# A change to a kernel

A Trainium2 kernel in raw Bass. Each change is traced through the code before it is run; then its result is given, and at the end why.

## The inputs

From the reference program:

~~~python
kernel_name = 'mk_gps_d1_gnn_r8_240d61'
~~~

The reference program's inputs, by name, type and shape:

~~~text
x: float32 [12500, 256]
src: int32 [212500]
dst: int32 [212500]
edge_weight: float32 [212500]
L0_gnn_W_l: float32 [256, 256]
L0_gnn_b_l: float32 [256]
L0_gnn_W_r: float32 [256, 256]
L0_mix_wq: float32 [256, 256]
L0_mix_bq: float32 [256]
L0_mix_wk: float32 [256, 256]
L0_mix_bk: float32 [256]
L0_mix_wv: float32 [256, 256]
L0_mix_bv: float32 [256]
L0_mix_wo: float32 [256, 256]
L0_mix_bo: float32 [256]
L0_ffn_Wr: float32 [256, 8]
L0_ffn_br: float32 [8]
L0_ffn_W1: float32 [8, 256, 512]
L0_ffn_b1: float32 [8, 512]
L0_ffn_W2: float32 [8, 512, 256]
L0_ffn_b2: float32 [8, 256]
L0_ffn_gamma: float32 [256]
L0_ffn_beta: float32 [256]
~~~

## The kernel

This version passes the check below. Parts that the changes do not touch are left out, as marked.

~~~python
import math
from contextlib import ExitStack
import concourse.bass as bass
from concourse import mybir
F32 = mybir.dt.float32
F16 = mybir.dt.float16
F32R = mybir.dt.float32r
I32 = mybir.dt.int32
ALU = mybir.AluOpType
ACT = mybir.ActivationFunctionType
AX = mybir.AxisListType
P = 128
EPS = 1e-5
def wait(eng, sem, value):
    if not (isinstance(value, int) and value <= 0):
        eng.wait_ge(sem, value)
def build_layer(nc, x, src, dst, W_l, b_l, W_r, wq, bq, wk, bk, wv, bv, wo, bo,
                Wr, br, W1, b1, W2, b2, gamma, beta, out):
    N, D = x.shape
    E = src.shape[0]
    NE, _, F = W1.shape
    C = D // P
# ... lines 23 to 25 left out
    QT = 4
    QR = QT * P
    NQ = N // QR
    TAIL = N - NQ * QR
    TAILS = [min(P, TAIL - P * s) for s in range(math.ceil(TAIL / P))]
    BN = 2 * P
    NB = math.ceil(N / BN)
# ... lines 33 to 36 left out
    TCOLS = NB * TB
    BATCH = [(0, 4), (4, 8), (8, 13), (13, 17), (17, 21), (21, 25), (25, 30), (30, 34)]
    NBT = len(BATCH)
    SLOTS = TB // 2
# ... lines 41 to 46 stand in the diff
    KEY_QUADS = [3 - b % 2 for b in range(DELAY)]
    KEYS_OF = [list(range(sum(KEY_QUADS[:b]), sum(KEY_QUADS[:b + 1]))) for b in range(DELAY)]
    assert sum(KEY_QUADS) == NQ + 1
    PARTS = 2
    XS = 2048.0
    RING = 12992
# ... lines 53 to 55 left out
    RUNS = [(k, k + LO.count(LO[k])) for k in range(TB) if k == 0 or LO[k] != LO[k - 1]]
# ... lines 57 to 59 left out
    assert all(len(set(LO[k0:k1])) == 1 for k0, k1 in BATCH)
    CAP = float(math.ceil(N * 1.25 / NE))
    GW = D + 4
    GT = math.ceil(N / P)
    assert TAIL > 0 and len(TAILS) == 2 and NQ % 2 == 0 and NB % 2 == 1 and BN * (NB - 1) == NQ * QR
# ... lines 65 to 68 left out
    with ExitStack() as ctx:
        def sb(name, shape, dtype=F32):
            return ctx.enter_context(nc.sbuf_tensor(name, shape, dtype))
        def sem(name):
            return ctx.enter_context(nc.semaphore(name))
        YT = NB * C * BN - (BN - TAIL)
        yT = sb("yT", [P, YT])
        with nc.sbuf_tensor("mats", [P, 6 * C * D], F32) as mats, nc.sbuf_tensor("edges", [P, 2 * TCOLS], F32) as edges, \
                nc.sbuf_tensor("ring", [P, RING], F32) as ring:
            pass
        W1_lo_t = sb("W1_lo_t", [P, 2 * C * F], F32R)
        sb("rest_of_mats", [P, 6 * C * D - 2 * C * F])
        W2_lo_t = sb("W2_lo_t", [P, NF * D], F32R)
        sb("rest_of_edges", [P, 2 * TCOLS - NF * D])
        HS = 4
        PART_WORDS = 2 * C * F + NF * D + 4 * C * QR + 2 * HS * QR
        parts = sb("parts", [P, PART_WORDS], F32R)
        sb("rest_of_ring", [P, RING - PART_WORDS])
        ohh = sb("ohh", [P, SLOTS * WIN], F16)
        work = sb("work", [P, 9 * 512])
        blo_b, gamma_b, beta_b = sb("blo_b", [P, 2 * D]), sb("gamma_b", [P, D]), sb("beta_b", [P, D])
        M_s, KS_s = sb("M_s", [P, C, D]), sb("KS_s", [P, C, P])
        Wr_s = sb("Wr_s", [P, C, NE])
        bq_c, bq1_c = sb("bq_c", [P, C]), sb("bq1_c", [P, C])
        br_r = sb("br_r", [1, NE])
        ident, ones = sb("ident", [P, P]), sb("ones", [P, P])
        minus_h = sb("minus_h", [P, P], F16)
        iota_f = sb("iota_f", [P, WIN + STRIP])
        rstd_a, nmr_a = sb("rstd_a", [P, (NQ + 1) * QT]), sb("nmr_a", [P, (NQ + 1) * QT])
        ysum = sb("ysum", [P, C, NB])
        flag = sb("flag", [1, 1], I32)
        cntp = sb("cntp", [P, 1])
        idxb = sb("idxb", [P, 2 * TB], I32)
        mv, bst = sb("mv", [P, 2 * QT, 2]), sb("bst", [P, 2 * QT, 6])
        rstd2, nmr2 = sb("rstd2", [P, QT]), sb("nmr2", [P, QT])
        cnts = sb("cnts", [P, 2])
        idx = edges[:, 0:TCOLS].bitcast(I32)
# ... lines 106 to 111 left out
        msgs = ring[:, 0:MSGS].bitcast(F16).rearrange("p (k r) -> p k r", r=SLOT)
        strips = ring[:, MSGS:MSGS + KEPT * SW].rearrange("p (n d) -> p n d", d=SW)
        assert MSGS + KEPT * SW <= RING
        oh = ohh[:, :].rearrange("p (k w) -> p k w", w=WIN)
        at = {"yT": DELAY * C * BN, "ring": 0}
        def early(n, whole="yT"):
# ... lines 118 to 124 stand in the diff
        kb1 = [early(2 * D) for _ in range(2)]
        ek = [early(2 * D) for _ in range(2)]
        phi = early(QT * D).rearrange("p (s d) -> p s d", d=D)
        kx_s = early(C * KXW).rearrange("p (c d) -> p c d", c=C)
        kxT = early(C * D).rearrange("p (c d) -> p c d", c=C)
        ks_r = early(D)[0:1, :]
        kvT = early(C * P).rearrange("p (c d) -> p c d", c=C)
        inside = [early(TCOLS) for _ in range(2)]
        raw = inside[0][:, 0:NCH * P].bitcast(I32).rearrange("p (c e) -> p c e", e=P)
        rawf = inside[1][:, 0:NCH * P].rearrange("p (c e) -> p c e", e=P)
        offs = early(TCOLS, "ring").bitcast(I32)
        b1k_b = early(D)
        bv_r = early(D)[0:1, :]
        mask = early(P)
        warm = early(1)
        iota_i = early(WIN, "ring").bitcast(I32)
        zeros = early(GW, "ring")
        wraw = [early(C * D).rearrange("p (c d) -> p c d", c=C) for _ in range(2)]
        g_parts = early(PARTS * D // 2, "ring").bitcast(F16)
        g_row = early(GW, "ring")
        g_src = early(1, "ring").bitcast(I32)
        g_dst = early(1, "ring")
        g_dsts = early(P, "ring")
        g_same = early(P, "ring")
        g_before = early(P, "ring")
        g_later = early(P, "ring")
        g_dup, g_pad, g_dup2, g_gap, g_dump = (early(1, "ring") for _ in range(5))
        g_dump_i, g_to = early(1, "ring").bitcast(I32), early(1, "ring").bitcast(I32)
        g_sum = early(GW, "ring")
        g_back = early(GW, "ring")
        g_cnt = early(1, "ring")
        g_mean = early(D, "ring")
        g_out = early(PARTS * D // 2, "ring").bitcast(F16)
        g_node_i, g_node = early(NB, "ring").bitcast(I32), early(NB, "ring")
        g_p, g_ra, g_rb = (early(1, "ring") for _ in range(3))
        assert at["yT"] <= YT and at["ring"] <= RING
        xr0, xn2, xT2, pq, qb, aggS, rl, x1, yr = (work[:, n * 512:(n + 1) * 512] for n in range(9))
        XR1 = MSGS + KEPT * SW
        xr = [xr0, ring[:, XR1:XR1 + 2 * D]]
        assert XR1 + 2 * D <= RING
        late_at = [0, PART_WORDS]
        def late(n, dtype=F32):
            k = 0 if dtype == F32R else 1
            late_at[k] += n
            return (parts, ring)[k][:, late_at[k] - n:late_at[k]]
# ... lines 170 to 176 left out
        y_hi, y_lo = ([late(C * QR, F32R).rearrange("p (c t) -> p c t", c=C) for _ in range(2)] for _ in range(2))
        h_hi, h_lo = ([late(QR, F32R) for _ in range(HS)] for _ in range(2))
        h_full = [late(QR), M_s[:, :, :].rearrange("p c d -> p (c d)")]
        rt = late(16 * NE)[0:1, :].rearrange("a (r n) -> a r n", n=NE)
        ysr, mean_c, gate_b = (late(C) for _ in range(3))
        gates, pick = late(2)[0:1, :], late(2)[0:1, :].bitcast(I32)
        b1_c = late(2 * FC).rearrange("p (e f) -> p e f", e=2)
        assert late_at[0] == PART_WORDS and late_at[1] <= RING
        z = [t.rearrange("p (s d) -> p s d", d=D)
             for t in (mats[:, 2 * C * F:2 * C * F + QT * D], edges[:, NF * D:NF * D + QT * D])]
# ... lines 187 to 189 left out
        y_in = [work[:, u * QT * D:(u + 1) * QT * D].rearrange("p (s d) -> p s d", d=D) for u in range(2)]
        x1_in = [work[:, (2 + u) * QT * D:(3 + u) * QT * D].rearrange("p (s d) -> p s d", d=D) for u in range(2)]
        pa = ctx.enter_context(nc.psum_tensor("pa", [P, 2, 512], F32))
        pc = ctx.enter_context(nc.psum_tensor("pc", [P, 2, 512], F32))
# ... lines 194 to 200 stand in the diff
            xr_loaded0 xr_loaded1 xn2_ready xt2_turned xt2_ready q_made eq_made phq_made nrm_made nrm_eps nrm_rec qhat_made
            cnt_max cnt_rec based o_made rl_made x1_made d_rstd d_stats
            y_made yt_turned yt_ready x1_stored y_stored
            route_step route_exp logits_made ysum_made mean_made picked gates_made gates_spread gates_taken
# ... lines 205 to 213 left out
        def quad_io(eng, table, tile, q, signal, store):
            if isinstance(q, int) and q == NQ:
                pairs = [(tile[0:n, t, :], table[q * QR + t * P:q * QR + t * P + n, :]) for t, n in enumerate(TAILS)]
            else:
                pairs = [(tile[:, :, :], quad_rows(table, q))]
            for a, b in pairs:
                (eng.dma_start(b, a) if store else eng.dma_start(a, b)).then_inc(signal, 16)
        def quad_dmas(q, u):
            if isinstance(q, int) and q == NQ:
                return 16 * (NQ // 2 + len(TAILS))
            return (q - u) * 8 + 16
        def block_io(eng, table, tile, d, signal, store):
            t3 = tile.rearrange("p (s d) -> p s d", d=D)
            if isinstance(d, int) and d == NB - 1:
                pairs = [(t3[0:n, t, :], table[d * BN + t * P:d * BN + t * P + n, :]) for t, n in enumerate(TAILS)]
            else:
                pairs = [(t3, table[bass.ds(d * BN, BN), :].rearrange("(s p) d -> p s d", p=P))]
            for a, b in pairs:
# ... lines 232 to 239 stand in the diff
            return TABLE[n] if n <= NQ else n - NQ - 1
        def stores_before(n):
            return 16 * (n // XB) + (16 if n % XB == 0 and n > 0 else 0)
        def table_stored(eng):
            for m in range(XB):
                eng.wait_ge(s[f"xn_stored{m}"], stores_before(m + XB * len(range(m, NQ + 1, XB))))
# ... lines 246 to 277 left out
            if isinstance(b, int) and b == NB - 1:
                return 16 * ((k1 - k0) * b + len(batch_tiles(b, q)))
            return 16 * (k1 - k0) * (b + 1)
        def is_int(v, n):
# ... lines 282 to 293 stand in the diff
        ROUTE_EXP = (3, 7, 21)
        W_LOADS, B_LOADS = 16 * 6, 16 * 7
        NG = math.ceil(NCH / 4)
        def hbank(f):
            return (pa if f % 4 < 2 else pc)[:, f % 2, :]
        def y_quad(part, q):
            at = q * 2 * C * BN
            if is_int(q, NQ):
                return [(part[:, c, 0:TAIL], yT[:, at + c * BN:at + c * BN + TAIL]) for c in range(C)]
            return [(part.rearrange("p c (b t) -> p b c t", b=2),
                     yT[:, bass.ds(at, 2 * C * BN)].rearrange("p (b c t) -> p b c t", b=2, c=C))]
# ... lines 305 to 319 left out
        while reached < BN:
            k = LO.index(max(lo for lo in LO if lo <= reached))
            COVER.append((k, reached, min(LO[k] + WIN, BN) - reached))
            assert 0 < COVER[-1][2] <= P and (reached >= TAIL or k < LAST)
# ... lines 324 to 326 left out
        def general_pool(pool):
# ... lines 328 to 335 left out
            with pool.Fori(0, ET) as t:
                pool.wait_ge(s["g_src_set"], t + 1)
                pool.sem_inc(s["waits_taken"], 1)
# ... lines 339 to 343 left out
                pool.sem_inc(s["waits_taken"], 1)
                pool.indirect_dma_start(out=sum_rows[:, :], out_offset=bass.IndirectOffsetOnAxis(ap=g_to, axis=0),
                                        in_=g_sum, in_offset=None, compute_op=ALU.add).then_inc(s["g_added"], 16)
# ... lines 347 to 358 left out
            pool.sem_inc(s["g_done"], 1)
# ... lines 360 to 366 left out
        def general_dve(dve):
# ... lines 368 to 374 left out
            with dve.Fori(0, ET) as t:
                V.tensor_tensor(g_dst, rel[:, bass.ds(t, 1)], offs[:, bass.ds(t, 1)], ALU.add)
# ... lines 377 to 383 left out
                V.tensor_tensor(g_row[:, 0:D], g_parts[:, 0:D], g_parts[:, D:2 * D], ALU.add)\
                    .then_inc(s["g_row_made"], 1)
                V.tensor_tensor(g_before, g_same, g_later, ALU.mult)
# ... lines 387 to 393 left out
                V.scalar_tensor_tensor(out=g_to, in0=g_gap, scalar=g_dup2, in1=g_dst, op0=ALU.mult, op1=ALU.add)\
# ... lines 395 to 398 left out
            with dve.Fori(0, GT) as t:
# ... lines 400 to 404 left out
                V.tensor_scalar(g_mean, g_back[:, 0:D], g_cnt, None, ALU.mult).then_inc(s["g_mean_step"], 1)
# ... lines 406 to 418 left out
            V.tensor_scalar(g_p, g_dump, float(GT * P), None, ALU.subtract)
            V.tensor_copy(g_node, g_node_i).then_inc(s["g_index"], 1)
            dve.wait_ge(s["g_index"], 1)
            for i, (k, node, n) in enumerate(COVER):
                V.tensor_scalar(idx3[:, :, k], g_node, float(node), N - 1.0, ALU.add, ALU.min)
                V.tensor_scalar(g_ra, g_p, float(n), None, ALU.is_lt)
                V.tensor_scalar(g_rb, g_p, node - LO[k] + 1.0, None, ALU.add).then_inc(s["g_index"], 1)
                dve.wait_ge(s["g_index"], 4 * i + 2)
                V.tensor_tensor(g_rb, g_rb, g_ra, ALU.mult).then_inc(s["g_index"], 1)
                dve.wait_ge(s["g_index"], 4 * i + 3)
                V.tensor_scalar(g_rb, g_rb, -1.0, None, ALU.add).then_inc(s["g_index"], 1)
# ... lines 430 to 436 left out
        def _(sp):
            def edge_list(lst):
                full, rest = (NCH - 1) * P, ET - (NCH - 1) * P
                sp.dma_start(raw[:, 0:NCH - 1, :], lst[0:full * P].rearrange("(c p e) -> p c e", p=P, e=P))\
                    .then_inc(s["raw_loaded"], 16)
                sp.dma_start(raw[0:rest - 1, NCH - 1, :], lst[full * P:(ET - 1) * P].rearrange("(p e) -> p e", e=P))\
                    .then_inc(s["raw_loaded"], 16)
# ... lines 444 to 454 stand in the diff
            for t, v in ((blo_b[:, 0:D], b_l), (blo_b[:, D:2 * D], bo), (gamma_b, gamma), (beta_b, beta)):
                sp.dma_start(t[:, :], v.partition_broadcast(P)).then_inc(s["biases_loaded"], 16)
            for t, v in ((bv_r, bv), (br_r, br)):
                sp.dma_start(t[:, :], v.rearrange("(a n) -> a n", a=1)).then_inc(s["biases_loaded"], 16)
            sp.dma_start(bq_c[:, :], bq.rearrange("(c p) -> p c", p=P), allow_slow_non_contiguous=True)\
                .then_inc(s["biases_loaded"], 16)
# ... lines 461 to 467 stand in the diff
                    sp.wait_ge(s["raw_padded"], 2)
                    edge_list(src)
            store_parts(NQ)
            if_general(sp, general_sp)
# ... lines 472 to 474 left out
            for kq in range(NQ + 1 - XB):
                sp.wait_ge(s["xn_ready"], NQ + kq + 2)
                load_x(NQ + 1 + XB + kq)
# ... lines 478 to 490 left out
            for n, e in enumerate(chosen):
# ... lines 492 to 499 left out
            for n, e in enumerate(chosen):
# ... lines 501 to 504 left out
            def stage5(q, u):
                if is_int(q, 0):
                    for v in range(2):
                        quad_io(sp, y_rows, y_in[v], v, s[f"yin_loaded{v}"], False)
                        quad_io(sp, x1_rows, x1_in[v], v, s[f"yin_loaded{v}"], False)
                sp.wait_ge(s["fin_made"], q + 1)
                quad_io(sp, out, x1_in[u], q, s[f"out_stored{u}"], True)
                if not (isinstance(q, int) and q + 2 > NQ):
                    quad_io(sp, y_rows, y_in[u], q + 2, s[f"yin_loaded{u}"], False)
                    sp.wait_ge(s[f"out_stored{u}"], quad_dmas(q, u))
                    quad_io(sp, x1_rows, x1_in[u], q + 2, s[f"yin_loaded{u}"], False)
# ... lines 516 to 519 left out
        def _(pool):
# ... lines 521 to 523 left out
            pool.affine_select(out=ident[:, :], in_=ident[:, :], compare_op=ALU.not_equal, fill=1.0, base=0,
                               pattern=[[-1, P]], channel_multiplier=1).then_inc(s["ident_set"], 1)
            for k0, k1 in RUNS:
                pool.iota(offs[:, :].rearrange("p (b k) -> p b k", k=TB)[:, :, k0:k1], pattern=[[BN, NB], [0, k1 - k0]],
# ... lines 528 to 533 stand in the diff
                if is_int(b, NB):
                    return
                for q in range(NBT):
                    if not batch_tiles(b, q):
                        continue
                    pool.wait_ge(s["idx_ready"], NBT * b + q + 1)
                    wait(pool, s["batch_used"], NBT * b + q - AHEAD + 1)
                    pool.sem_inc(s["waits_taken"], 1)
# ... lines 542 to 548 left out
        def _(act):
            def tiles_of(q):
                return list(enumerate(TAILS)) if q == NQ else [(t, P) for t in range(QT)]
            def normalise(n):
                q = quad_of(n)
                act.wait_ge(s["p1_stats"], GROUP_OF[n] + 1)
# ... lines 555 to 561 stand in the diff
                act.wait_ge(s["xn_ready"], n + 1)
                act.wait_ge(s["half_ready"], n + 1)
                if n >= XB:
                    act.wait_ge(s[f"xn_stored{n % XB}"], stores_before(n))
                for v, r in whole(quad_of(n)):
                    ins = nc.scalar.activation(xp[n % XB][0:r, v, 0:D], xnb[n % XB][0:r, v, 0:D], ACT.Copy)
                ins.then_inc(s["hi_made"], 1)
            def second_part(n):
                act.wait_ge(s["lo_left"], n + 1)
                for h, v, r in halves(quad_of(n)):
                    ins = nc.scalar.activation(xp[n % XB][0:r, v, D:2 * D],
                                               pair(pd[:, 2 * (n % 2) + h, :])[0:r, 0:v.stop - v.start, :], ACT.Copy)
                ins.then_inc(s["lo_made"], 1)
            def key_rows(kq):
                if kq > NQ:
                    return
# ... lines 578 to 588 stand in the diff
                act.wait_ge(s["xt_turned"], kq + 1)
                w = TAIL if kq == NQ else QR
                nc.scalar.activation(xTb[kq % 2][:, :, 0:w], pd[:, 0:2, 0:w], ACT.Copy).then_inc(s["xt_made"], 1)
            def exp_keys(kq):
# ... lines 593 to 617 left out
            def block_tiles(d):
                return list(enumerate(TAILS)) if is_int(d, NB - 1) else [(0, P), (1, P)]
            def block_xn(b, u):
                act.wait_ge(s[f"xr_loaded{u}"], xr_dmas(b, u))
                wait(act, s["based"], b)
                for t, n in block_tiles(b):
                    col = b * 2 + t
                    ins = nc.scalar.activation(xn2[0:n, t * D:(t + 1) * D], xr[u][0:n, t * D:(t + 1) * D], ACT.Identity,
                                               bias=nmr_a[0:n, bass.ds(col, 1)], scale=rstd_a[0:n, bass.ds(col, 1)])
# ... lines 627 to 642 left out
            def block_queries(b):
                act.wait_ge(s["q_made"], b + 1)
                wait(act, s["qhat_made"], b)
# ... lines 646 to 649 left out
                for c in range(C):
                    ins = nc.scalar.activation(qb[:, c * BN:(c + 1) * BN], pd[:, 1, c * BN:(c + 1) * BN],
                                               ACT.Identity, bias=bq1_c[:, c:c + 1])
                ins.then_inc(s["eq_made"], 1)
            def rectified(d):
                act.wait_ge(s["o_made"], d + 1)
                wait(act, s["x1_made"], d)
                nc.scalar.activation(pair(rl), pd[:, 2:4, 0:D], ACT.Relu).then_inc(s["rl_made"], 1)
            def block_y(d):
                act.wait_ge(s["d_stats"], d + 1)
                wait(act, s["y_stored"], 16 * d)
                wait(act, s["yt_turned"], d)
                for t, n in block_tiles(d):
                    ins = nc.scalar.activation(yr[0:n, t * D:(t + 1) * D], x1[0:n, t * D:(t + 1) * D], ACT.Identity,
                                               bias=nmr2[0:n, t:t + 1], scale=rstd2[0:n, t:t + 1])
                ins.then_inc(s["y_made"], 1)
            def block_yT(d):
                act.wait_ge(s["yt_turned"], d + 1)
                w = TAIL if is_int(d, NB - 1) else BN
                for c in range(C):
                    ins = nc.scalar.activation(yT[:, bass.ds(d * C * BN + c * BN, w)], pd[:, 1, c * BN:c * BN + w],
# ... lines 671 to 698 left out
            def copy_sums(d):
                act.wait_ge(s["agg_taken"], d + 1)
                wait(act, s["o_made"], d)
                nc.scalar.activation(aggS, yT[:, d * C * BN:(d + 1) * C * BN], ACT.Copy).then_inc(s["agg_copied"], 1)
# ... lines 703 to 774 left out
            def hidden(q, f):
                w = TAIL if is_int(q, NQ) else QR
                act.wait_ge(s["h_made"], NF * q + f + 1)
                wait(act, s["hl_made"], NF * q + f - 1)
# ... lines 779 to 781 left out
                if f == HS - 1:
                    wait(act, s["o5_made"], 2 * q)
                else:
                    wait(act, s["l2_done"], l2_chunks(q, f - HS))
# ... lines 786 to 792 left out
            def normalise_z(q, u):
                act.wait_ge(s["f_stats"], q + 1)
                for t, n in (enumerate(TAILS) if is_int(q, NQ) else [(t, P) for t in range(QT)]):
                    ins = nc.scalar.activation(z[u][0:n, t, :], z[u][0:n, t, :], ACT.Identity,
# ... lines 797 to 808 left out
        def _(pe):
            mm = nc.tensor.matmul
            def key_tiles(kq, pr):
                return (list(enumerate(TAILS)) if kq == NQ else [(t, P) for t in range(QT)])[2 * pr:2 * pr + 2]
            def turn_rows(kq):
                pe.wait_ge(s["xn_ready"], NQ + kq + 2)
                if kq == 0:
                    pe.wait_ge(s["lo_made"], NQ + 1)
                for pr in range(2):
                    for t, n in key_tiles(kq, pr):
                        for c in range(C):
                            ins = nc.tensor.transpose(pd[:, c, t * P:t * P + n], xnb[kq % 2][0:n, t, c * P:(c + 1) * P],
                                                      ident[0:n, 0:n])
                ins.then_inc(s["xt_turned"], 1)
            def keys(kq, pr, b):
                if not key_tiles(kq, pr):
                    return
                if pr == 0:
                    pe.wait_ge(s["xt_made"], kq + 1)
                else:
                    wait(pe, s["agg_taken"], b if kq > KEYS_OF[b][0] else b - 1)
# ... lines 830 to 834 left out
            def add_keys(kq, pr):
# ... lines 836 to 838 left out
                for t, n in key_tiles(kq, pr):
                    for c in range(C):
                        ins = mm(pc[:, c, 0:KXW], phi[0:n, t, c * P:(c + 1) * P], xnb[kq % 2][0:n, t, :],
                                 start=kq == 0 and t == 0, stop=kq == NQ and t == len(TAILS) - 1)
                if pr == 1 or kq == NQ:
                    ins.then_inc(s["kx_done"], 1)
            def turn_list(n, groups):
                pe.wait_ge(s["raw_float"], n + 1)
                for g in groups:
                    wait(pe, s["raw_taken"], NG * n + g - 1)
# ... lines 849 to 854 left out
            def low_parts(g):
                for n in TABLE_GROUPS[g]:
                    pe.wait_ge(s["hi_made"], n + 1)
                    wait(pe, s["lo_made"], n - 1)
                    for h, v, r in halves(quad_of(n)):
                        o = pair(pd[:, 2 * (n % 2) + h, :])[0:r, 0:v.stop - v.start, :]
                        mm(o, ident[0:r, 0:r], xnb[n % XB][0:r, v, 0:D], start=True, stop=False)
                        ins = mm(o, minus_h[0:r, 0:r], xp[n % XB][0:r, v, 0:D], start=False, stop=True)
                    ins.then_inc(s["lo_left"], 1)
# ... lines 864 to 877 left out
            for g in range(len(TABLE_GROUPS)):
# ... lines 879 to 909 left out
            def turn_xn(d):
                pe.wait_ge(s["xn2_ready"], d + 1)
                wait(pe, s["nrm_eps"], d)
                for h in range(2):
                    n = TAILS[h] if is_int(d, NB - 1) else P
# ... lines 915 to 918 left out
            def queries(d, o):
                pe.wait_ge(s["xt2_ready"], d + 1)
                wait(pe, s["yt_ready"], d - 1)
# ... lines 922 to 934 left out
            def product(a, w, at, d, h, last=False):
                for c in range(C):
                    ins = mm(pd[:, 2 + h, at:at + D], a[:, c * BN + h * P:c * BN + (h + 1) * P], w[:, c, :],
                             start=False, stop=last and c == C - 1, skip_group_check=True)
                return ins
            def base(d, h, u):
                if is_int(d, 0):
                    pe.wait_ge(s["m_taken"], 1)
                wait(pe, s["x1_made"], d)
# ... lines 944 to 948 left out
                n = TAILS[h] if is_int(d, NB - 1) else P
# ... lines 950 to 969 left out
            def turn_y(d):
# ... lines 971 to 973 left out
                for h in range(2):
                    n = TAILS[h] if is_int(d, NB - 1) else P
# ... lines 976 to 979 left out
            def turn_sums(d, u, to):
                pe.wait_ge(s["strips_scaled"], d + 1)
                wait(pe, s["agg_taken"], d)
# ... lines 983 to 1006 left out
            def key_work(b, k, u):
                for j, kq in enumerate(KEYS_OF[b]):
# ... lines 1009 to 1045 left out
            def stage3(b, u):
# ... lines 1047 to 1055 left out
                for q in range(NBT):
                    ks = batch_tiles(b, q)
                    for k in ks:
# ... lines 1059 to 1071 left out
                        if begins:
                            wait(pe, s["strip_taken"], NS * b + t)
# ... lines 1074 to 1092 left out
            def layer1(q, u, f):
# ... lines 1094 to 1099 left out
                wait(pe, s["h_act"], NF * q + f - 3)
# ... lines 1101 to 1105 left out
            def layer2(q, u, f):
# ... lines 1107 to 1109 left out
                if f == 0:
                    wait(pe, s["z_made"], 2 * q - 2)
                tiles = list(enumerate(TAILS)) if is_int(q, NQ) else [(t, P) for t in range(QT)]
# ... lines 1113 to 1135 left out
        def _(dve):
            V = nc.vector
            V.memset(minus1[:, :], -1.0)
            dve.wait_ge(s["ident_set"], 2)
# ... lines 1140 to 1145 stand in the diff
            for u in range(2):
                V.memset(xnb[u][:, :, D:KXW], 1.0)
            V.memset(ones[:, :], 1.0).then_inc(s["mask_step"], 1)
            dve.wait_ge(s["mask_step"], 1)
# ... lines 1150 to 1153 left out
            def row_stats(tiles, r, done, value, rs, nm, fill=(), factor=1.0):
                wait(dve, s[done], value - 1)
                for t, (v, n) in enumerate(tiles):
                    ins = V.bn_stats(bst[0:n, t, :], v)
                ins.then_inc(s[r], 1)
                dve.wait_ge(s[r], STATS_STEPS * (value - 1) + 1)
                dve.sem_inc(s["waits_taken"], 1)
                for t, (v, n) in enumerate(tiles):
                    ins = V.bn_aggr(mv[0:n, t, :], bst[0:n, t, :])
                ins.then_inc(s[r], 1)
                dve.wait_ge(s[r], STATS_STEPS * (value - 1) + 2)
                k = len(tiles)
                v, h, ys, yi = nv[:, 0:k], nh[:, 0:k], rs, ny[:, 0:k]
                chain, count = [STATS_STEPS * (value - 1) + 2], [0]
                def then(ins):
                    chain[0] = chain[0] + 1
                    count[0] += 1
                    ins.then_inc(s[r], 1)
                    for at_step, work in fill:
                        if at_step == count[0]:
                            work()
                    dve.wait_ge(s[r], chain[0])
                then(V.tensor_scalar(v, mv[:, 0:k, 1], EPS, factor ** -2, ALU.add, ALU.mult))
                then(V.tensor_scalar(h.bitcast(I32), v.bitcast(I32), 1, None, ALU.logical_shift_right))
                then(V.tensor_scalar(yi.bitcast(I32), h.bitcast(I32), -1.0, float(0x5F3759DF), ALU.mult, ALU.add))
                for n in range(NEWTON):
                    then(V.tensor_tensor(h, yi, yi, ALU.mult))
                    then(V.scalar_tensor_tensor(out=h, in0=h, scalar=-0.5, in1=v, op0=ALU.mult, op1=ALU.mult))
                    then(V.scalar_tensor_tensor(out=ys if n == NEWTON - 1 else yi, in0=h, scalar=1.5, in1=yi,
                                                op0=ALU.add, op1=ALU.mult))
                V.scalar_tensor_tensor(out=nm, in0=mv[:, 0:k, 0], scalar=-1.0, in1=rs, op0=ALU.mult, op1=ALU.mult)\
                    .then_inc(s[done], 1)
            def add_bias(q, pr):
                if pr == 0:
                    wait(dve, s["phi_made"], 2 * q)
# ... lines 1189 to 1191 left out
                V.tensor_tensor(pair(kb1[pr]), pair(pd[:, 2 + pr, :]), bc(b1k_b[:, :], 2), ALU.add)\
                    .then_inc(s["kb_made"], 1)
            def feature(q, pr):
                if pr == 1 and q == NQ:
                    return
                dve.wait_ge(s["ek_made"], 2 * q + pr + 1)
# ... lines 1198 to 1211 stand in the diff
                    dve.wait_ge(s["p1_stats"], g + 1)
# ... lines 1213 to 1219 stand in the diff
                dve.wait_ge(s["raw_loaded"], 48 * (n + 1))
                V.tensor_copy(rawf, raw).then_inc(s["raw_float"], 1)
                if n == 0:
# ... lines 1223 to 1236 left out
            def lists(g):
# ... lines 1238 to 1245 left out
                if g == 8:
# ... lines 1247 to 1249 left out
                    V.tensor_scalar(bq1_c[:, :], bq_c[:, :], 1.0, None, ALU.add)
# ... lines 1251 to 1253 left out
                if g == 9:
                    dve.wait_ge(s["mask_step"], 2)
                    V.scalar_tensor_tensor(out=inside[1], in0=rel, scalar=WIN - 1.0, in1=inside[0], op0=ALU.is_le,
                                           op1=ALU.mult).then_inc(s["mask_step"], 1)
                if g == 10:
                    dve.wait_ge(s["mask_step"], 3)
                    V.tensor_reduce(cntp[:, :], inside[1], AX.X, ALU.add).then_inc(s["flag_sum"], 1)
                if g == 12:
                    dve.wait_ge(s["flag_added"], 1)
                    V.tensor_scalar(flag[:, :], pa[0:1, 0, 0:1], float(E), None, ALU.is_lt).then_inc(s["flag_set"], 1)
            dve.wait_ge(s["iota_set"], 1)
            V.tensor_copy(iota_f[:, WIN:WIN + STRIP], iota_i[:, 0:STRIP])
# ... lines 1266 to 1273 stand in the diff
            dve.wait_ge(s["p1_stats"], len(TABLE_GROUPS))
            dve.wait_ge(s["xn_ready"], NQ + 1)
            V.tensor_scalar(rstd_a[:, 0:GT], rstd_a[:, 0:GT], 1.0 / XS, None, ALU.mult)
            V.tensor_scalar(nmr_a[:, 0:GT], nmr_a[:, 0:GT], 1.0 / XS, None, ALU.mult).then_inc(s["rows_unscaled"], 1)
# ... lines 1278 to 1282 left out
            def key_matrices():
# ... lines 1284 to 1287 left out
                for c in range(C):
                    V.tensor_scalar(KS_s[:, c, :], mask, kx_s[:, c, D:D + 1], None, ALU.mult)
# ... lines 1290 to 1293 left out
                V.tensor_tensor(kvT, pair(pd[:, 2, 0:C * P]), bc(mask, 2), ALU.mult).then_inc(s["kv_taken"], 1)
# ... lines 1295 to 1297 left out
            def one_hots(b, q):
# ... lines 1299 to 1301 left out
                wait(dve, s["batch_used"], NBT * b + q - NBT // 2 + 1)
# ... lines 1303 to 1308 left out
            def join_strips(d, u):
# ... lines 1310 to 1313 left out
                V.tensor_tensor(own[low, :, 0:D + 1], own[low, :, 0:D + 1], strips[low, NS * u:NS * u + 3:2, 0:D + 1], ALU.add)\
                    .then_inc(s["halves_added"], 1)
                for g in range(1 if last else 2):
                    V.tensor_tensor(own[high, g, 0:D + 1], own[high, g, 0:D + 1],
                                    strips[high, (NS * u + 2 * g + 2) % KEPT, 0:D + 1], ALU.add)\
                        .then_inc(s["halves_added"], 1)
                dve.wait_ge(s["halves_added"], 3 * d + (2 if last else 3))
                V.tensor_scalar(cnts[:, :], own[:, :, D], 1.0, XS, ALU.max, ALU.mult).then_inc(s["cnt_max"], 1)
# ... lines 1322 to 1324 left out
            def take_sums(d):
                wait(dve, s["o_made"], d)
                wait(dve, s["x1_made"], d)
                dve.wait_ge(s["agg_made"], d + 1)
                V.tensor_copy(aggS, pc[:, 1, :]).then_inc(s["agg_taken"], 1)
            def middle(d):
                dve.wait_ge(s["rl_made"], d + 1)
                wait(dve, s["x1_stored"], 16 * d)
                wait(dve, s["y_made"], d)
                V.tensor_tensor(pair(x1), pair(rl), pd[:, 2:4, D:2 * D], ALU.add).then_inc(s["x1_made"], 1)
            def middle_stats(d):
                dve.wait_ge(s["x1_made"], d + 1)
                rows = TAILS if is_int(d, NB - 1) else [P, P]
                row_stats([(x1[0:n, t * D:(t + 1) * D], n) for t, n in enumerate(rows)],
# ... lines 1339 to 1343 left out
            def normalise_queries(b):
                dve.wait_ge(s["nrm_made"], b + 1)
                V.tensor_scalar(qb, pd[:, 0, :], 1e-6, None, ALU.add).then_inc(s["nrm_eps"], 1)
# ... lines 1347 to 1349 left out
                V.tensor_tensor(pq, pq, qb, ALU.mult).then_inc(s["qhat_made"], 1)
# ... lines 1351 to 1371 left out
            def keep_sums(d, turned):
                dve.wait_ge(s["agg_made"], d + 1)
                V.tensor_copy(yT[:, d * C * BN:(d + 1) * C * BN], turned).then_inc(s["agg_taken"], 1)
# ... lines 1375 to 1433 left out
            V.tensor_reduce(ysr[:, :], ysum[:, :, :], AX.X, ALU.add).then_inc(s["ysum_made"], 1)
            dve.wait_ge(s["ysum_made"], 1)
            V.tensor_scalar(mean_c[:, :], ysr[:, :], 1.0 / N, None, ALU.mult).then_inc(s["mean_made"], 1)
            V.tensor_copy(rt[:, R_IO, :], iota_f[0:1, 0:NE])
            steps = [0]
            def step(ins):
                steps[0] += 1
                ins.then_inc(s["route_step"], 1)
                dve.wait_ge(s["route_step"], steps[0])
            def row(n, w=NE, at=0):
                return rt[:, n, at:at + w]
            dve.wait_ge(s["logits_made"], 1)
            step(V.tensor_tensor(row(R_LG), pd[0:1, 0, 0:NE], br_r[:, :], ALU.add))
            step(V.tensor_reduce(row(R_MX1, 1), row(R_LG), AX.X, ALU.max))
            step(V.tensor_scalar(row(R_MX1, 1), row(R_MX1, 1), -1.0, None, ALU.mult))
            assert steps[0] == ROUTE_EXP[0]
            dve.wait_ge(s["route_exp"], 1)
            step(V.reciprocal(row(R_S1, 1), row(R_S1, 1)))
            step(V.tensor_scalar(row(R_RW), row(R_E1), row(R_S1, 1), CAP / N, ALU.mult, ALU.min))
            step(V.tensor_reduce(row(R_MX2, 1), row(R_RW), AX.X, ALU.max))
            step(V.tensor_scalar(row(R_MX2, 1), row(R_MX2, 1), -1.0, None, ALU.mult))
            assert steps[0] == ROUTE_EXP[1]
            dve.wait_ge(s["route_exp"], 2)
            step(V.reciprocal(row(R_S2, 1), row(R_S2, 1)))
            step(V.tensor_scalar(row(R_W), row(R_E2), row(R_S2, 1), None, ALU.mult))
            step(V.tensor_reduce(row(R_M, 1), row(R_W), AX.X, ALU.max))
            def first_at(values, largest, n):
                step(V.tensor_scalar(row(R_T), values, largest, float(NE), ALU.is_lt, ALU.mult))
                step(V.tensor_tensor(row(R_U), row(R_T), row(R_IO), ALU.add))
                step(V.tensor_reduce(row(R_I, 1, n), row(R_U), AX.X, ALU.min))
            first_at(row(R_W), row(R_M, 1), 0)
            step(V.tensor_scalar(row(R_T), row(R_IO), row(R_I, 1), -2.0, ALU.is_equal, ALU.mult))
            step(V.tensor_tensor(row(R_W2), row(R_W), row(R_T), ALU.add))
            step(V.tensor_reduce(row(R_M, 1, 1), row(R_W2), AX.X, ALU.max))
            first_at(row(R_W2), row(R_M, 1, 1), 1)
            step(V.tensor_tensor(row(R_M, 1, 2), row(R_M, 1, 1), row(R_M, 1, 0), ALU.subtract))
            V.tensor_copy(pick[:, :], row(R_I, 2)).then_inc(s["picked"], 1)
            step(V.tensor_scalar(row(R_G, 1, 2), row(R_M, 1, 2), 1.0, None, ALU.mult))
            assert steps[0] == ROUTE_EXP[2]
            dve.wait_ge(s["route_exp"], 3)
            step(V.tensor_scalar(row(R_G, 1), row(R_G, 1, 1), 1.0, None, ALU.add))
            step(V.reciprocal(gates[:, 0:1], row(R_G, 1)))
            V.tensor_tensor(gates[:, 1:2], gates[:, 0:1], row(R_G, 1, 1), ALU.mult).then_inc(s["gates_made"], 1)
# ... lines 1477 to 1479 left out
            def split_y(q, u):
                dve.wait_ge(s["yh_made"], q + 1)
                for (out, v), (hi, _) in zip(y_quad(y_lo[u], q), y_quad(y_hi[u], q)):
# ... lines 1483 to 1489 left out
            def split_w2(e):
                dve.wait_ge(s[f"w2_loaded{e}"], 16)
                fs = slice(e * FC, (e + 1) * FC)
                V.tensor_scalar(W2_hi[:, fs, :], W2_s[:, fs, :], gate_b[:, e:e + 1], None, ALU.mult)\
                    .then_inc(s["w2_hi_made"], 1)
                dve.wait_ge(s["w2_hi_made"], e + 1)
                V.scalar_tensor_tensor(out=W2_lo[:, fs, :], in0=W2_s[:, fs, :], scalar=gate_b[:, e:e + 1],
                                       in1=W2_hi[:, fs, :], op0=ALU.mult, op1=ALU.subtract).then_inc(s["w2_split"], 1)
            def mix_b2():
                dve.wait_ge(s["b2_loaded"], 32)
                V.tensor_scalar(b2a, b2_b[:, 0, :], gate_b[:, 0:1], None, ALU.mult).then_inc(s["mask_step"], 1)
                dve.wait_ge(s["mask_step"], 4)
                V.scalar_tensor_tensor(out=b2m, in0=b2_b[:, 1, :], scalar=gate_b[:, 1:2], in1=b2a, op0=ALU.mult,
                                       op1=ALU.add).then_inc(s["b2_made"], 1)
# ... lines 1504 to 1510 left out
            def tiles_of(q):
                return list(enumerate(TAILS)) if is_int(q, NQ) else [(t, P) for t in range(QT)]
            def pre_add(q, u):
# ... lines 1514 to 1516 left out
                V.tensor_tensor(y_in[u][:, 0:n, :], y_in[u][:, 0:n, :], bc(b2m[:, :], n), ALU.add)\
                    .then_inc(s["yb_made"], 1)
            def add_beta(q, u):
                n = len(tiles_of(q))
                V.tensor_tensor(x1_in[u][:, 0:n, :], x1_in[u][:, 0:n, :], bc(beta_b[:, :], n), ALU.add)\
                    .then_inc(s["xb_made"], 1)
            def add_y(q, u):
                dve.wait_ge(s["yb_made"], q + 1)
                wait(dve, s["fin_made"], q - 1)
                pairs = len(tiles_of(q)) // 2
                for pr in range(pairs):
                    dve.wait_ge(s["o5_made"], 2 * q + pr + 1)
                    V.tensor_tensor(z[u][:, 2 * pr:2 * pr + 2, :], pair(pd[:, 2 * u + pr, :]),
                                    y_in[u][:, 2 * pr:2 * pr + 2, :], ALU.add).then_inc(s["z_made"], 1)
            def stats_z(q, u, fill=()):
                tiles = tiles_of(q)
                dve.wait_ge(s["z_made"], 2 * q + len(tiles) // 2)
                wait(dve, s["zn_made"], q)
                row_stats([(z[u][0:n, t, :], n) for t, n in tiles], "f_rstd", "f_stats", q + 1,
                          rstd2[:, 0:len(tiles)], nmr2[:, 0:len(tiles)], fill)
            def scale_z(q, u):
                n = len(tiles_of(q))
                dve.wait_ge(s["zn_made"], q + 1)
                V.tensor_tensor(z[u][:, 0:n, :], z[u][:, 0:n, :], bc(gamma_b[:, :], n), ALU.mult).then_inc(s["f_scaled"], 1)
            def finish(q, u):
# ... lines 1542 to 1544 left out
                V.tensor_tensor(x1_in[u][:, 0:n, :], x1_in[u][:, 0:n, :], z[u][:, 0:n, :], ALU.add)\
# ... lines 1546 to 1591 left out
~~~

## The check

Each version is built for the chip and then run in the instruction-level simulator with its race detector on. The run must end, and the outputs must be finite and agree with the reference within bounds. A version can fail by a data race, a semaphore race, a deadlock, NaN or inf, wrong values, a read of memory that it has not written, or a refusal by the build. The simulator fills memory that was never written with NaN and refuses most reads of bytes that still belong to an earlier tile. The race detector takes semaphore waits and drains, with what follows from them, as order. Queue order serves between TensorE's matmuls and transposes, except in the row-tile case below; on another engine it does not order a compute instruction's write after an earlier compute instruction's read, whatever the distance. It also counts as data races, when nothing orders them, two engines on one PSUM bank and 32-partition quadrant, reads included; two matmuls from different row tiles of one tiling mode into one bank and quadrant; and two Pool instructions in which different Q7 cores both read or both write the same 16 partitions, the cores being counted from each operand's start partition. A wait on an engine's compute instruction covers its earlier compute instructions. Most reads of SBUF or PSUM bytes last written under another tensor's name are refused, padding included.

## Change 1, to the kernel above

~~~diff
--- before.py
+++ after.py
@@ -41,6 +41,7 @@
     AHEAD = NBT
     DELAY = 10
     XB = 4
+    XI = 6
     TABLE = [NQ] + list(range(NQ))
     TABLE_GROUPS = [(0,), (1,)] + [(n, n + 1) for n in range(2, NQ, 2)] + [(NQ,)]
     GROUP_OF = {n: g for g, ns in enumerate(TABLE_GROUPS) for n in ns}
@@ -118,7 +119,7 @@
             at[whole] += n
             return (yT if whole == "yT" else ring)[:, at[whole] - n:at[whole]]
         KXW = D + 1
-        xin = [early(QT * D).rearrange("p (s d) -> p s d", d=D) for _ in range(XB)]
+        xin = [early(QT * D, whole).rearrange("p (s d) -> p s d", d=D) for whole in ["ring"] + ["yT"] * XB + ["ring"]]
         xnb = [early(QT * KXW).rearrange("p (s d) -> p s d", d=KXW) for _ in range(XB)]
         xTb = [early(C * QR).rearrange("p (c t) -> p c t", c=C) for _ in range(2)]
         xp = [early(QT * PARTS * D // 2, "ring").bitcast(F16).rearrange("p (s d) -> p s d", d=PARTS * D) for _ in range(XB)]
@@ -194,7 +195,7 @@
         pd = ctx.enter_context(nc.psum_tensor("pd", [P, 4, 512], F32))
         names = """waits_taken iota_set iota_float iota_placed mask_step wk_loaded consts_set ident_set raw_padded raw_loaded raw_float raw_turned raw_taken
             flag_sum flag_added flag_set w_loaded biases_loaded wlr_turned wlr_taken bias1_set
-            x_loaded0 x_loaded1 x_loaded2 x_loaded3 p1_rstd p1_stats rows_unscaled half_ready hi_made lo_left lo_made xn_ready xn_stored0 xn_stored1 xn_stored2 xn_stored3 xt_turned xt_made
+            x_loaded0 x_loaded1 x_loaded2 x_loaded3 x_loaded4 x_loaded5 p1_moments p1_step p1_stats rows_unscaled half_ready hi_made lo_left lo_made xn_ready xn_stored0 xn_stored1 xn_stored2 xn_stored3 xt_turned xt_made
             k_made kb_made ek_made phi_made kx_done kx_taken kxT_made kxT_taken kv_made kv_taken m_made m_taken
             idx_ready gathered0 gathered1 gathered2 gathered3 gathered4 gathered5
             gathered6 gathered7 oh_ready batch_used strip_taken halves_added strips_scaled agg_made agg_taken agg_copied
@@ -232,8 +233,10 @@
                 (eng.dma_start(b, a) if store else eng.dma_start(a, b)).then_inc(signal, 16)
         def block_dmas(d):
             return 16 * (d + len(TAILS)) if isinstance(d, int) and d == NB - 1 else 16 * (d + 1)
+        def x_slot(n):
+            return n % XI if n <= NQ else 1 + (n - NQ - 1) % XB
         def x_dmas(n):
-            return 16 * (n // XB + 1) + sum(16 for tail in (0, 2 * NQ + 1) if tail <= n and tail % XB == n % XB)
+            return sum(32 if quad_of(m) == NQ else 16 for m in range(n + 1) if x_slot(m) == x_slot(n))
         def xr_dmas(d, u):
             return 16 * (d // 2 + len(TAILS)) if isinstance(d, int) and d == NB - 1 else 8 * d + (16 - 8 * u)
         def quad_of(n):
@@ -282,12 +285,17 @@
             return isinstance(v, int) and v == n
         def whole(q):
             return [(slice(t, t + 1), n) for t, n in enumerate(TAILS)] if is_int(q, NQ) else [(slice(0, QT), P)]
+        def group_rows(g):
+            return [(n, t, r) for n in TABLE_GROUPS[g]
+                    for t, r in (enumerate(TAILS) if quad_of(n) == NQ else [(t, P) for t in range(QT)])]
         def halves(q):
             if is_int(q, NQ):
                 return [(t, slice(t, t + 1), n) for t, n in enumerate(TAILS)]
             return [(h, slice(2 * h, 2 * h + 2), P) for h in range(2)]
         minus1 = sb("minus1", [P, 1])
         nv, nh, ny = (sb(n, [P, 2 * QT]) for n in ("nv", "nh", "ny"))
+        moments = sb("moments", [P, 2, 2 * QT, 2])
+        pv, ph, py = (sb(n, [P, 2 * QT]) for n in ("pv", "ph", "py"))
         NEWTON = 3
         STATS_STEPS = 5 + 3 * NEWTON
         (R_LG, R_E1, R_RW, R_E2, R_W, R_T, R_W2, R_IO, R_MX1, R_S1, R_MX2, R_S2, R_M, R_I, R_G, R_U) = range(16)
@@ -444,11 +452,11 @@
                 sp.dma_start(raw[rest - 1:rest, NCH - 1, 0:E - (ET - 1) * P],
                              lst[(ET - 1) * P:E].rearrange("(a e) -> a e", a=1)).then_inc(s["raw_loaded"], 16)
             def load_x(n):
-                quad_io(sp, x, xin[n % XB], quad_of(n), s[f"x_loaded{n % XB}"], False)
+                quad_io(sp, x, xin[x_slot(n)], quad_of(n), s[f"x_loaded{x_slot(n)}"], False)
             def store_parts(n):
                 sp.wait_ge(s["lo_made"], n + 1)
                 quad_io(sp, xn_table, xp[n % XB], quad_of(n), s[f"xn_stored{n % XB}"], True)
-            for n in range(XB):
+            for n in range(XI):
                 load_x(n)
             sp.wait_ge(s["raw_padded"], 1)
             edge_list(dst)
@@ -461,7 +469,8 @@
             for q in range(NQ + 1):
                 sp.wait_ge(s["xn_ready"], q + 1)
                 sp.wait_ge(s["half_ready"], q + 1)
-                load_x(q + XB)
+                if q + XI <= NQ + XB:
+                    load_x(q + XI)
                 if q > 0:
                     store_parts(q - 1)
                 if q == 3:
@@ -528,6 +537,29 @@
                           base=LO[k0], channel_multiplier=0).then_inc(s["iota_set"], 1)
             for t, m in ((wq_s, wq), (wv_s, wv), (wo_s, wo), (wraw[0], W_l), (wraw[1], W_r), (Wr_s, Wr)):
                 pool.dma_start(t[:, :, :], m.rearrange("(c p) n -> p c n", p=P)).then_inc(s["w_loaded"], 16)
+            POOL_STEPS = 2 + 3 * NEWTON
+            def inverse_roots(g):
+                w = len(group_rows(g))
+                at = quad_of(TABLE_GROUPS[g][0]) * QT
+                v, h, y, ys = pv[:, 0:w], ph[:, 0:w], py[:, 0:w], rstd_a[:, at:at + w]
+                count = [0]
+                def step(ins):
+                    count[0] += 1
+                    ins.then_inc(s["p1_step"], 1)
+                    pool.wait_ge(s["p1_step"], POOL_STEPS * g + count[0])
+                pool.wait_ge(s["p1_moments"], 2 * g + 2)
+                step(pool.tensor_scalar(v, moments[:, g % 2, 0:w, 1], EPS, XS ** -2, ALU.add, ALU.mult))
+                step(pool.tensor_scalar(y.bitcast(I32), v.bitcast(I32), -0.5, float(0x5F3759DF), ALU.mult, ALU.add))
+                for n in range(NEWTON):
+                    step(pool.tensor_tensor(h, y, y, ALU.mult))
+                    step(pool.scalar_tensor_tensor(out=h, in0=h, scalar=-0.5, in1=v, op0=ALU.mult, op1=ALU.mult))
+                    step(pool.scalar_tensor_tensor(out=ys if n == NEWTON - 1 else y, in0=h, scalar=1.5, in1=y,
+                                                   op0=ALU.add, op1=ALU.mult))
+                assert count[0] == POOL_STEPS
+                pool.scalar_tensor_tensor(out=nmr_a[:, at:at + w], in0=moments[:, g % 2, 0:w, 0], scalar=-1.0, in1=ys,
+                                          op0=ALU.mult, op1=ALU.mult).then_inc(s["p1_stats"], 1)
+            for g in range(len(TABLE_GROUPS)):
+                inverse_roots(g)
             if_general(pool, general_pool)
             table_stored(pool)
             def stage3(b, u):
@@ -555,7 +587,7 @@
                 wait(act, s["lo_made"], n - XB + 1)
                 for t, r in tiles_of(q)[1 if q == NQ else 2:]:
                     col = q * QT + t
-                    ins = nc.scalar.activation(xnb[n % XB][0:r, t, 0:D], xin[n % XB][0:r, t, :], ACT.Identity,
+                    ins = nc.scalar.activation(xnb[n % XB][0:r, t, 0:D], xin[x_slot(n)][0:r, t, :], ACT.Identity,
                                                bias=nmr_a[0:r, col:col + 1], scale=rstd_a[0:r, col:col + 1])
                 ins.then_inc(s["xn_ready"], 1)
             def first_part(n):
@@ -578,11 +610,11 @@
                 load = NQ + 1 + kq
                 act.wait_ge(s["rows_unscaled"], 1)
                 act.wait_ge(s["lo_made"], NQ + 1)
-                act.wait_ge(s[f"x_loaded{load % XB}"], x_dmas(load))
+                act.wait_ge(s[f"x_loaded{x_slot(load)}"], x_dmas(load))
                 wait(act, s["kx_done"], kq - 1)
                 for t, n in tiles_of(kq):
                     col = kq * QT + t
-                    ins = nc.scalar.activation(xnb[kq % 2][0:n, t, 0:D], xin[load % XB][0:n, t, :], ACT.Identity,
+                    ins = nc.scalar.activation(xnb[kq % 2][0:n, t, 0:D], xin[x_slot(load)][0:n, t, :], ACT.Identity,
                                                bias=nmr_a[0:n, col:col + 1], scale=rstd_a[0:n, col:col + 1])
                 ins.then_inc(s["xn_ready"], 1)
             def take_turned(kq):
@@ -1140,6 +1172,7 @@
             V.tensor_scalar(minus_h[:, :], ident[:, :], -1.0, None, ALU.mult)
             V.memset(zeros[:, :], 0.0)
             V.memset(mv[:, :, :], 1.0)
+            V.memset(moments[:, :, :, :], 1.0)
             V.memset(mask, 0.0)
             V.memset(rel[:, NCH * P:TCOLS], -1.0)
             V.memset(idx[:, NCH * P:TCOLS], 0)
@@ -1198,14 +1231,18 @@
                 V.scalar_tensor_tensor(out=phi[:, 2 * pr:2 * pr + 2, :], in0=pair(ek[pr]), scalar=1.0,
                                        in1=pair(kb1[pr]), op0=ALU.min, op1=ALU.max).then_inc(s["phi_made"], 1)
             def group_stats(g):
-                quads = [quad_of(n) for n in TABLE_GROUPS[g]]
-                rows = [(xin[n % XB][0:r, t, :], r) for n, q in zip(TABLE_GROUPS[g], quads)
-                        for t, r in (enumerate(TAILS) if q == NQ else [(t, P) for t in range(QT)])]
+                rows = group_rows(g)
                 for n in TABLE_GROUPS[g]:
-                    dve.wait_ge(s[f"x_loaded{n % XB}"], x_dmas(n))
-                at_q = quads[0] * QT
-                row_stats(rows, "p1_rstd", "p1_stats", g + 1,
-                          rstd_a[:, at_q:at_q + len(rows)], nmr_a[:, at_q:at_q + len(rows)], (), XS)
+                    dve.wait_ge(s[f"x_loaded{x_slot(n)}"], x_dmas(n))
+                wait(dve, s["p1_stats"], g - 1)
+                for t, (n, at, r) in enumerate(rows):
+                    ins = V.bn_stats(bst[0:r, t, :], xin[x_slot(n)][0:r, at, :])
+                ins.then_inc(s["p1_moments"], 1)
+                dve.wait_ge(s["p1_moments"], 2 * g + 1)
+                dve.sem_inc(s["waits_taken"], 1)
+                for t, (n, at, r) in enumerate(rows):
+                    ins = V.bn_aggr(moments[0:r, g % 2, t, :], bst[0:r, t, :])
+                ins.then_inc(s["p1_moments"], 1)
             def half_rows(g):
                 for n in TABLE_GROUPS[g]:
                     q = quad_of(n)
@@ -1213,7 +1250,7 @@
                     wait(dve, s["lo_made"], n - XB + 1)
                     for t in range(1 if q == NQ else 2):
                         col = q * QT + t
-                        ins = V.tensor_scalar(xnb[n % XB][:, t, 0:D], xin[n % XB][:, t, :], rstd_a[:, col:col + 1],
+                        ins = V.tensor_scalar(xnb[n % XB][:, t, 0:D], xin[x_slot(n)][:, t, :], rstd_a[:, col:col + 1],
                                               nmr_a[:, col:col + 1], ALU.mult, ALU.add)
                     ins.then_inc(s["half_ready"], 1)
             def float_list(n):
@@ -1266,8 +1303,10 @@
             V.tensor_copy(iota_f[:, 0:WIN], iota_i).then_inc(s["iota_float"], 1)
             for g in range(len(TABLE_GROUPS)):
                 group_stats(g)
-                half_rows(g)
+                if g > 0:
+                    half_rows(g - 1)
                 lists(g)
+            half_rows(len(TABLE_GROUPS) - 1)
             dve.wait_ge(s["wk_loaded"], 32)
             V.tensor_scalar(b1k_b[:, :], b1k_b[:, :], 1.0, None, ALU.add).then_inc(s["bias1_set"], 1)
             dve.wait_ge(s["bias1_set"], 1)
~~~

### Trace

1. The hunks, in order.
- XI = 6 is added.
- `xin` becomes six buffers, numbers 0 and 5 in `ring`, 1 to 4 in `yT`.
- Semaphores x_loaded4, x_loaded5, p1_moments and p1_step are added; p1_rstd goes.
- `x_slot` is added and `x_dmas` counts by slot.
- `group_rows`, `moments` [P,2,8,2] and `pv`, `ph`, `py` [P,8] are added.
- SP: six first loads, then guarded loads of q + XI.
- Pool: `inverse_roots(g)` for each group, writing rstd_a and nmr_a and incrementing p1_step and p1_stats.
- ACT: `xin` and x_loaded are indexed by `x_slot`.
- DVE: a memset of `moments`; `group_stats` now issues only bn_stats into `bst` and bn_aggr into `moments`; `half_rows` is indexed by `x_slot`; the loop delays `half_rows` by one group.

2. Sizes. KEY_QUADS alternates 3 and 2 over DELAY = 10, summing to 25, so NQ = 24. TABLE has 25 entries. TABLE_GROUPS is (0), (1), (2,3) to (22,23), (24): 14 groups, numbers 0 to 13. Group g from 2 to 12 holds n = 2g-2 and 2g-1.

3. Do the load slots get reused safely? n = 0..5 load at once into slots 0..5. At q = 0 SP waits xn_ready 1 and half_ready 1, then loads n = 6 into slot 0, whose readers were n = 0. At q = 18, n = 24 goes to slot 0 after n = 18, also slot 0. The key loads are n = 25..28 at q = 19..22, into slots 1..4; the earlier tenants are n = 19..22, whose slots are 1, 2, 3, 4. The guard `q + XI <= NQ + XB` stops at n = 28. The bn_stats reads precede the half_rows that signals half_ready, and that half_rows waits p1_stats of its group, which follows bn_aggr. The slots hold.

4. Do the counts in `x_dmas` agree? Slot 0 gets n = 0 (tail, 32), then 6, giving 48, then 12, giving 64. The DMAs of `quad_io` add 16 each and two for the tail. The sum matches. For n = 25, slot 1 has n = 1, 7, 13, 19 and 25 (quad 0), 80 in all. Consistent.

5. Are `moments` bytes written before Pool reads them? Tail tiles fill only some partitions, but the added memset sets all to 1.0 ahead of the `ones` memset, whose mask_step wait covers it. Pool waits `p1_moments >= 2g + 2`, and each group adds two. The read is ordered after bn_aggr. Only DVE increments that semaphore.

6. Is the half of `moments` reused too early? Group g writes half g % 2 after `wait(dve, s["p1_stats"], g - 1)`, which means groups 0..g-2 have finished on Pool. The last Pool read of that half is the nmr_a instruction of group g-2, carrying the increment. This one is closed by that wait.

7. Is Pool's arithmetic legal and sound? The operands are all SBUF and start at partition 0, so no PSUM is touched. Each step waits on its own p1_step, 11 per group, equal to POOL_STEPS. The reuse of `pv` by group g+1 follows p1_moments only, so does the last reader of `pv` finish first? Its reader is a scalar_tensor_tensor with a p1_step wait. `py` is read by the last stepped instruction, also waited. The seed uses -0.5 on the int32 view in fp32; three Newton steps absorb the rounding. No fault there.

8. What protects `bst`? In the old path `row_stats` began with `wait(dve, s[done], value - 1)`, so for group g it waited p1_stats >= g, the last instruction of group g-1, which came after that group's bn_aggr. The new path waits p1_stats >= g-1, one group weaker. `bst` has a single copy: `V.bn_stats(bst[0:r, t, :], ...)` in group g overwrites the tiles that `V.bn_aggr(moments..., bst[0:r, t, :])` of group g-1 read. Only `moments` was doubled.

9. Could another wait between bn_aggr(g-1) and bn_stats(g) cover it? The order on DVE is group_stats(g-1), half_rows(g-2), lists(g-1), group_stats(g). half_rows(g-2) waits p1_stats >= g-1, meaning Pool finished group g-2; that says nothing of bn_aggr(g-1). Its half_ready is not waited on here by DVE.

10. Last trip, g = 13. bn_aggr(12) reads tiles 0..7 and raises p1_moments to 26. half_rows(11) waits p1_stats >= 12, which is Pool's group 11, and lo_made for n = 20, 21, hence at most 18. lists(12) waits flag_added 1, which descends from flag_sum in lists(10). group_stats(13) waits x_loaded0 for n = 24, a load issued after half_ready 19, which is n = 18, in half_rows(10), issued after group_stats(11). It then waits p1_stats >= 12. None of these needs bn_aggr(12) to be done, and bn_stats(13) writes tiles 0..3.

11. Middle and early trips. At g = 11, lists(10) waits mask_step 3, raised in lists(9), ahead of bn_aggr(10). The x_loaded waits for n = 20, 21 come from half_ready of n = 14, 15, in half_rows(8). Again bn_aggr(10) is not covered. At g = 1 the p1_stats wait is skipped altogether, and only lists(0) lies between. The general lines of `lists` (1238-1245) are left out; a wait there could cover some trips, but the numbered branches shown for g = 9, 10 and 12 bring nothing late enough.

12. Does DVE queue order suffice? By the check, on an engine other than TensorE it does not order a write after an earlier read. The Trainium skill's page on VectorE describes the DRAIN as a start-to-start gap and not a visibility fence, so it gives no ordering to rely on. The write after read on `bst` stands.

13. Remaining places. The delayed half_rows puts more before ACT and PE progress; whether lists(g) waits on PE work behind low_parts(g), which would now close a cycle, rests on omitted lines of the PE loop. The ring growth has its own assert on `at["ring"]`. `rstd_a` scaling still follows p1_stats 14 and xn_ready 25.

14. Weighing: the unordered reuse of `bst` is visible in the printed lines and independent of schedule for a detector that counts only waits and drains, with what follows from them. A deadlock through hidden lines is possible but not shown. The forecast is a data race on `bst` between one group's bn_aggr and the next group's bn_stats.

Verdict before the run: it fails with a data race (chance of passing: 17 in 100).

### Result

The version was refused by the build.

~~~text
ValueError: I-502: Engine Pool is invalid for TensorScalarPtr instruction. Must be DVE. A scalar_tensor_tensor runs only on the Vector engine (DVE), and the compiler refuses the program. Use nc.vector.scalar_tensor_tensor
  line 1628, in kernel: build_layer(nc, *args, out)
  line 528, in build_layer: @block.gpsimd
  line 562, in _: inverse_roots(g)
  line 555, in inverse_roots: step(pool.scalar_tensor_tensor(out=h, in0=h, scalar=-0.5, in1=v, op0=ALU.mult, op1=ALU.mult))
~~~

## Trying a fix

The build refuses `pool.scalar_tensor_tensor(out=h, ...)` in `inverse_roots`, called at g = 0: that form is lowered to TensorScalarPtr, which Pool lacks. Change 1 moved the root arithmetic from DVE to Pool and kept the fused form at three places: both later lines of the Newton loop and the closing `nmr_a` line. A repair that stays on Pool can split them into `tensor_scalar` and `tensor_tensor`, forms the same build accepted on Pool just above, and recount `POOL_STEPS`: 2 + 4 * 3 + 1 = 15. Negating the mean inside `nmr_a` itself avoids a scratch whose last read no Pool wait would close. The refusal also hid step 8's fault: `bst` is rewritten after waiting only `p1_stats >= g - 1`; waiting `p1_moments >= 2 * g` supplies bn_aggr's completion.

~~~diff
--- before.py
+++ after.py
@@ -538,5 +538,5 @@
             for t, m in ((wq_s, wq), (wv_s, wv), (wo_s, wo), (wraw[0], W_l), (wraw[1], W_r), (Wr_s, Wr)):
                 pool.dma_start(t[:, :, :], m.rearrange("(c p) n -> p c n", p=P)).then_inc(s["w_loaded"], 16)
-            POOL_STEPS = 2 + 3 * NEWTON
+            POOL_STEPS = 3 + 4 * NEWTON
             def inverse_roots(g):
                 w = len(group_rows(g))
@@ -553,10 +553,11 @@
                 for n in range(NEWTON):
                     step(pool.tensor_tensor(h, y, y, ALU.mult))
-                    step(pool.scalar_tensor_tensor(out=h, in0=h, scalar=-0.5, in1=v, op0=ALU.mult, op1=ALU.mult))
-                    step(pool.scalar_tensor_tensor(out=ys if n == NEWTON - 1 else y, in0=h, scalar=1.5, in1=y,
-                                                   op0=ALU.add, op1=ALU.mult))
+                    step(pool.tensor_tensor(h, h, v, ALU.mult))
+                    step(pool.tensor_scalar(h, h, -0.5, 1.5, ALU.mult, ALU.add))
+                    step(pool.tensor_tensor(ys if n == NEWTON - 1 else y, h, y, ALU.mult))
+                nm = nmr_a[:, at:at + w]
+                step(pool.tensor_scalar(nm, moments[:, g % 2, 0:w, 0], -1.0, None, ALU.mult))
                 assert count[0] == POOL_STEPS
-                pool.scalar_tensor_tensor(out=nmr_a[:, at:at + w], in0=moments[:, g % 2, 0:w, 0], scalar=-1.0, in1=ys,
-                                          op0=ALU.mult, op1=ALU.mult).then_inc(s["p1_stats"], 1)
+                pool.tensor_tensor(nm, nm, ys, ALU.mult).then_inc(s["p1_stats"], 1)
             for g in range(len(TABLE_GROUPS)):
                 inverse_roots(g)
@@ -1236,4 +1237,5 @@
                     dve.wait_ge(s[f"x_loaded{x_slot(n)}"], x_dmas(n))
                 wait(dve, s["p1_stats"], g - 1)
+                wait(dve, s["p1_moments"], 2 * g)
                 for t, (n, at, r) in enumerate(rows):
                     ins = V.bn_stats(bst[0:r, t, :], xin[x_slot(n)][0:r, at, :])
~~~

Pool now uses only `tensor_scalar` and `tensor_tensor`; each of the 15 steps is waited, and the last instruction touches no scratch that the next group rewrites. The `p1_moments` wait orders `bst` reuse and can be met, since DVE raised those counts earlier. The remaining risk is a cycle in left-out PE or ACT lines, where `lists(g)` might need work behind the delayed `half_rows`, or ring bytes reused too early. That outweighs doubt about the int32 seed on Pool. Chance of passing: 66 in 100.

The patched version passed the check.

The run confirms that the split forms build and that the patched version passes the check; it was not run on a chip. The patch cures the refusal for the check, giving up the fused form: 15 stepped instructions instead of 11. The `bst` wait was not tested alone; doubling `bst` would also serve. "no Pool wait would close" is false of `ph`: the next group's first `p1_step` wait precedes its rewrite. It holds for `pv`.

## Why change 1 failed

A `scalar_tensor_tensor` belongs to DVE alone; the rule comes from the build's message. Before the change this arithmetic stood in `row_stats`, issued as `V.scalar_tensor_tensor`, so the rule was met. The same function's opening wait on the previous group's last instruction guarded `bst`. The added `p1_moments` wait restores that order and has nothing to do with the refusal.

On a chip. The build refuses this version, so no program exists and nothing reaches a chip.

The trace in hindsight. Step 7 went wrong. It asked whether Pool's arithmetic is legal, but tested only memory, start partition, step waits and the rounding of the seed, then closed with "No fault there"; it even named a scalar_tensor_tensor as the reader of `pv`. That Pool accepts this instruction was assumed. The printed code gave a sign, not proof: every compute use of it before the change is `V.scalar_tensor_tensor`, while the printed Pool compute is `affine_select` and `iota`.

Steps 8 to 12 found a weaker wait on `bst`. The patched version adds an order there, but no run had that hazard alone, so it is not shown. It also rests on left-out lines: a wait in `lists` on PE work that follows the previous group's `half_ready` would order the reuse, so step 14's "visible in the printed lines" claims too much. Ranking the race first in step 14 was wrong, since a build refusal comes before any race can be seen. Step 8's "one group weaker" recounts correctly.

To carry over. When a change moves arithmetic from one engine to another, check that the new engine accepts each moved instruction before studying its ordering; a scalar_tensor_tensor runs on VectorE alone.
